# A change to a kernel

A Trainium2 kernel in raw Bass. Each change is traced through the code before it is run; then its result is given, and at the end why.

## The inputs

The reference program's inputs, by name, type and shape:

~~~text
x: float32 [2, 512, 128]
ctx_1024: float32 [2, 154, 128]
L0_xattn_sa_ln_g: float32 [128]
L0_xattn_sa_ln_b: float32 [128]
L0_xattn_sa_in_w: float32 [384, 128]
L0_xattn_sa_in_b: float32 [384]
L0_xattn_sa_out_w: float32 [128, 128]
L0_xattn_sa_out_b: float32 [128]
L0_xattn_ca_q_ln_g: float32 [128]
L0_xattn_ca_q_ln_b: float32 [128]
L0_xattn_ca_kv_ln_g: float32 [128]
L0_xattn_ca_kv_ln_b: float32 [128]
L0_xattn_ca_in_w: float32 [384, 128]
L0_xattn_ca_in_b: float32 [384]
L0_xattn_ca_out_w: float32 [128, 128]
L0_xattn_ca_out_b: float32 [128]
L0_xattn_moe_ln_g: float32 [128]
L0_xattn_moe_ln_b: float32 [128]
L0_xattn_router_w: float32 [8, 128]
L0_xattn_router_b: float32 [8]
L0_xattn_e_fc1_w: float32 [8, 512, 128]
L0_xattn_e_fc1_b: float32 [8, 512]
L0_xattn_e_fc2_w: float32 [8, 128, 512]
L0_xattn_e_fc2_b: float32 [8, 128]
~~~

## The kernel

This version passes the check below. Parts that the changes do not touch are left out, as marked.

~~~python
from contextlib import ExitStack
import concourse.bass as bass
from concourse import mybir
F32 = mybir.dt.float32
F32R = mybir.dt.float32r
BF16 = mybir.dt.bfloat16
I32 = mybir.dt.int32
U32 = mybir.dt.uint32
ALU = mybir.AluOpType
ACT = mybir.ActivationFunctionType
AX = mybir.AxisListType
P = 128
B, S, D = 2, 512, 128
T = 154
H, DH = 16, 8
E, FF = 8, 512
EPS = 1e-5
QT = S // P
FC = FF // P
TB = T - P
G = H // 4
SCALE = float(DH) ** -0.5
Q_PARTS = (0, 0, 1)
K_PARTS = (0, 1, 0)
PRODUCTS = 3
SELF_MAX_ROW = 3
CROSS_MAX_ROW = 11
# ... lines 28 to 30 left out
C_ROUTER = C_FC1_B + E * FC
C_REP_B = C_ROUTER + E
C_REP_LOW_B = C_REP_B + 2 * G
C_LOW = C_REP_LOW_B + 2 * G
C_CROSS = C_LOW + 2
N_COLS = C_CROSS + 1
R_SA_OUT, R_CA_OUT, R_ROUTER = 0, D, 2 * D
N_ROWS = 2 * D + E
SLOTS = 3
REGIONS = 4
PICKS = 2
PLACES = PICKS * S
TILES = PLACES // P
CELLS = TILES + E - 1
DIGITS = 8
WORDS = 2
BITS = 3
FF_BITS, P_BITS, FC_BITS = FF.bit_length() - 1, P.bit_length() - 1, FC.bit_length() - 1
ROW = D + 2
WIDTH = (D, ROW)
HIDDEN = 3
STAGES = 3
OUT_BUFS = 8
SELF_MAX = B * G * 8
SELF_SCORES = B * G * 8
SELF_PV = B * G * 4
WARM_UP = 14
ORDER_OF_STEPS = """
# ... lines 59 to 76 left out
    q:3 scores:67 pv:33 pv:32 oc:8 scores:73 scores:69 oT:10 pv:34 scores:74 pv:35 oT:8 oc:9 scores:75 pv:38-39
    oc:11 oT:9 oT:11 max:86 max:84 osT:2 max:85 max:87 proj:2 neg:13 max:81 max:94 ln:4 mT:13 max:80 max:82-83 hat:4
    scores:81 max:93 scores:79 neg:12 max:95 hT:4 max:92 max:90 mT:12 max:89 router:0 neg:15 max:88 max:91 mT:15
    gates:0 neg:14 scores:80 pv:43 scores:76 pv:42 mT:14 oc:13 scores:87 scores:86 scores:85 place:0 pv:47
    scores:77-78 pv:46 oc:15 gT:0 scores:82 pv:40 oT:13 pv:41 oc:12 scores:84 oT:15 scores:83 scat:0 pv:45 oT:12
    pv:44 oc:14 oT:14 loadx:0 osT:3 proj:3 ln:5 regs:0 stage:0-2 xT:0-1 e1:0-2 hat:5 hT:5 stage:3 e2:0-1 e1:3
    router:1 stage:4-5 e2:2 gates:1 e1:4 stage:6 e1:5 stage:7 e2:3-4 stage:8 place:1 est:0 e1:6 est:1-2 e1:7 est:3
    e2:5 stage:9 e1:8 b2:0 stage:10 e2:6 regs:1 est:4 e2:7 e1:9-10 scat:1 e2:8 stage:11-12 est:5 e2:9 e1:11 e2:10
    est:6 e1:12 e2:11 stage:13 e1:13 est:7 stage:14 e2:12 loadx:1 xT:2 stage:15 est:8 e1:14 est:9 xT:3 e2:13-14
    e1:15 stage:16 est:10 stage:17 est:11-12 e1:16 est:13 stage:18 est:14 pick:0-7 e1:17 e2:15-16 stage:19-20 e1:18 e2:17
    est:15 e1:19 e2:18 e1:20 e2:19 stage:21-22 egat:0 stage:23 e1:21 stage:24 e1:22 stage:25 e2:20 e1:23 est:16
    e2:21 stage:26 est:17 e1:24 est:18 e2:22 est:19 e2:23 est:20 e1:25 e2:24 store:0 e1:26 est:21-22 e2:25 stage:27
    e1:27 e2:26 est:23 stage:28 est:24-26 e1:28 e2:27 stage:29 e1:29 e2:28 est:27-28 e2:29 gT:1 est:29 b2:1 egat:1
    store:1
"""
def make_plan():
    plan = []
    for word in ORDER_OF_STEPS.split():
        kind, _, numbers = word.partition(":")
        first, _, last = numbers.partition("-")
        plan.extend((kind, n) for n in range(int(first), int(last or first) + 1))
    return plan
PLAN = make_plan()
ORDER = {step: sum(s[0] == step[0] for s in PLAN[:n]) for n, step in enumerate(PLAN)}
MISC_KINDS = ("hT", "q", "k", "v", "ctx_T", "ctx_k", "ctx_vA", "ctx_vB", "mT", "oT", "osT", "proj", "router", "gT", "b2", "place",
              "xT")
MISC_USE = {step: n for n, step in enumerate(s for s in PLAN if s[0] in MISC_KINDS)}
def group_of_max(n):
    return n // 8 if n < SELF_MAX else B * G + (n - SELF_MAX) // 4
def maxima_of(g):
    return range(8 * g, 8 * g + 8) if g < B * G else range(SELF_MAX + 4 * (g - B * G), SELF_MAX + 4 * (g - B * G) + 4)
def quad_of_scores(n):
    return n // 8 if n < SELF_SCORES else B * G + (n - SELF_SCORES) // 3
def pv_of_scores(n):
    if n < SELF_SCORES:
        return n // 2
    c, i = (n - SELF_SCORES) // 3, (n - SELF_SCORES) % 3
    return SELF_PV + 2 * c + i // 2
def scores_of_pv(m):
    return [n for n in range(SELF_SCORES + 3 * B * G) if pv_of_scores(n) == m]
def pvs_of_quad(q):
    return range(4 * q, 4 * q + 4) if q < B * G else range(SELF_PV + 2 * (q - B * G), SELF_PV + 2 * (q - B * G) + 2)
def quad_of_pv(m):
    return m // 4 if m < SELF_PV else B * G + (m - SELF_PV) // 2
def first_pv(q):
    return min(pvs_of_quad(q), key=lambda m: ORDER["pv", m])
def last_pv(q):
    return max(pvs_of_quad(q), key=lambda m: ORDER["pv", m])
def region(m):
    return 4 * (ORDER["pv", m] % REGIONS)
def number_slots():
    s_ring, m_ring, ring = {}, {}, []
    for step in PLAN:
        if step[0] in ("scores", "e1"):
            s_ring[step] = len(s_ring)
            ring.append(("s", s_ring[step]))
        elif step[0] in ("max", "qk0", "e2"):
            m_ring[step] = len(m_ring)
            ring.append(("m", m_ring[step]))
    return s_ring, m_ring, ring
S_RING, M_RING, RING = number_slots()
RING_PLACE = {use: n for n, use in enumerate(RING)}
def slot(engine, r):
    return RING_PLACE[engine, r] % SLOTS
def build(nc, x, ctx_in, w_in, w_rep, w_out, cols, rows, fc1_w, fc2_w, fc2_b, out, sorted_rows, expert_rows):
    ctx = ExitStack()
    with ctx:
        def sb(name, shape, dt=F32):
            return ctx.enter_context(nc.sbuf_tensor(name, shape, dt))
        def sem(name):
            return ctx.enter_context(nc.semaphore(name))
# ... lines 148 to 169 left out
        k_part = sb("k_part", [P, 2, S], F32R)
# ... lines 171 to 178 left out
        x_rows = sb("x_rows", [P, B, QT, ROW])
# ... lines 180 to 182 left out
        hT = sb("hT", [P, 2, S])
# ... lines 184 to 187 left out
        oT = sb("oT", [P, S])
# ... lines 189 to 202 left out
        fc1_stage = sb("fc1_stage", [P, STAGES, FF])
        hidden = sb("hidden", [P, 2 * FC, S])
        xT = sb("xT", [P, B, TILES + 1, P])
        spare = hidden[:, HIDDEN:].rearrange("p c s -> p (c s)")
        xs = [spare[:, TILES * WIDTH[0] * b:TILES * (WIDTH[0] * b + WIDTH[b])].rearrange("p (t c) -> p t c", t=TILES)
              for b in range(B)]
        e_out = k_part[:, :, :].bitcast(F32).rearrange("p a (k d) -> p (a k) d", d=D)
        y_sb = q_part[:, :, :].bitcast(F32).rearrange("p a (k d) -> p (a k) d", d=D)
        upper = sb("upper", [P, P], BF16)
        count = sb("count", [P, 16], I32)
        count_f = sb("count_f", [P, 16])
        place = sb("place", [P, TILES + CELLS], I32)
# ... lines 215 to 223 left out
        experts_at = sb("experts_at", [1, B, WORDS], I32)
        at_all = sb("at_all", [P, QT, E])
        at_part = sb("at_part", [P, PICKS, QT, E])
        at_sum = sb("at_sum", [P, PICKS, QT])
        cell_at_part = sb("cell_at_part", [P, PICKS, QT, E])
        at = sb("at", [P, B, PICKS, QT], U32)
        cell_at = sb("cell_at", [P, PICKS, QT], U32)
        pick_gate = sb("pick_gate", [P, B, PICKS, QT])
        row_part = sb("row_part", [P, TILES, E])
        row_expert = sb("row_expert", [P, TILES])
        row_to = sb("row_to", [P, TILES])
# ... lines 235 to 238 left out
        ps_r = ctx.enter_context(nc.psum_tensor("ps_r", [P, SLOTS, 2, 512], F32))
        ps_o = ctx.enter_context(nc.psum_tensor("ps_o", [P, 512], F32))
        ps_x = ctx.enter_context(nc.psum_tensor("ps_x", [P, 512], F32))
# ... lines 242 to 252 left out
        misc_filled, misc_read = sem("misc_filled"), sem("misc_read")
# ... lines 254 to 256 left out
        q_moved = {n: sem(f"q_moved{n}") for n in (1, 2, 3)}
        k_moved, kc_moved = sem("k_moved"), sem("kc_moved")
        diag_ready, pairs_cleared, pairs_ready = sem("diag_ready"), sem("pairs_cleared"), sem("pairs_ready")
        m_filled, m_read = sem("m_filled"), sem("m_read")
        max_split, max_turned = sem("max_split"), sem("max_turned")
        max_moved = [sem(f"max_moved{i}") for i in range(2)]
# ... lines 263 to 265 left out
        o_normed, base_ready, mid_ready = sem("o_normed"), sem("base_ready"), sem("mid_ready")
        logits_shifted, logits_exped, gates_ready = sem("logits_shifted"), sem("logits_exped"), sem("gates_ready")
        counts_ready, upper_ready, chosen_ready = sem("counts_ready"), sem("upper_ready"), sem("chosen_ready")
        spare_ready = sem("spare_ready")
        cells_ready, placed, sent_to = sem("cells_ready"), sem("placed"), sem("sent_to")
        scattered = [sem(f"scattered{b}") for b in range(B)]
        xs_loaded = [[sem(f"xs_loaded{b}{h}") for h in range(2)] for b in range(B)]
        e_ready = sem("e_ready")
        staged = [sem(f"staged{k}") for k in range(STAGES)]
        e_sent = [sem(f"e_sent{k}") for k in range(OUT_BUFS)]
# ... lines 276 to 279 left out
        for step in PLAN:
# ... lines 281 to 284 left out
        def phase_input(p):
            return (x_sb, x_mid, x_out)[p // 2][:, p % 2]
        def product_rows(tile, r, offset, width):
            pitch = tile.shape[1] * tile.shape[2] * (tile.shape[3] if len(tile.shape) == 4 else 1)
            return bass.AP(tensor=tile, offset=r * pitch + offset, ap=[[4 * pitch, 4 * DH], [1, width]]).bitcast(F32)
        def max_row(row, b, g):
            pitch = B * G * S
            return bass.AP(tensor=q_tile, offset=row * pitch + (b * G + g) * S,
                           ap=[[32 * pitch, 4], [1, S]]).bitcast(F32)
        def sends(k, end):
            return sum(n % OUT_BUFS == k for n in range(CELLS, end))
        def load_words(engine, b):
            _, loaded = nc.values_load_multi_w_load_instructions(
                experts_at[0:1, b], engines=(engine,), min_val=0, max_val=(1 << BITS * DIGITS) - 1,
                skip_runtime_bounds_check_because="VectorE sums eight digits of three bits, each under E")
            return loaded
        def expert_times(words, i, bits):
            word, shift = words[i // DIGITS], BITS * (i % DIGITS) - bits
            if shift >= 0:
                return (word >> shift) & (E - 1 << bits)
            return (word & (E - 1 << BITS * (i % DIGITS))) * (1 << -shift)
        block = ctx.enter_context(nc.Block())
        @block.sync
        def _(sp):
# ... lines 309 to 318 left out
            for step in PLAN:
                kind, n = step
                if kind == "q":
# ... lines 322 to 324 left out
                    for g in range(G):
                        for r, part in enumerate(Q_PARTS):
                            sp.dma_start(product_rows(q_tile, r, (n % 2 * G + g) * S, S),
                                         q_part[32 * g:32 * g + 32, part, :].bitcast(F32)).then_inc(q_moved[n], 16)
                elif kind == "k":
                    sp.wait_ge(k_low, ORDER[step] + 1)
                    sp.wait_ge(k_cleared, 1)
                    for g in range(G):
                        for r, part in enumerate(K_PARTS):
                            sp.dma_start(product_rows(k_tile, r, (n * G + g) * S, S),
                                         k_part[32 * g:32 * g + 32, part, :].bitcast(F32)).then_inc(k_moved, 16)
                elif kind == "ctx_k":
                    sp.wait_ge(k_low, 2)
                    sp.wait_ge(kc_cleared, 2)
                    for g in range(G):
                        for r, part in enumerate(K_PARTS):
                            sp.dma_start(product_rows(kc_tile, r, g * B * T, B * T),
                                         k_part[32 * g:32 * g + 32, part, 0:B * T].bitcast(F32)).then_inc(kc_moved, 16)
                elif kind == "mT":
                    o = ORDER[step]
# ... lines 345 to 347 left out
                    for part in range(2):
                        sp.dma_start(max_row(row + 4 * part, b, g),
                                     max_rows[16 * part:16 * part + 16, o % 2]).then_inc(max_moved[o % 2], 16)
                elif kind == "load_fc":
                    if ORDER[step] == 0:
                        sp.wait_ge(m_read, max(M_RING["qk0", g] for g in range(G)) + 1)
                    sp.dma_start(fc2_sb[:, n], fc2_w[:, n]).then_inc(fc_loaded, 16)
                elif kind == "loadx":
                    sp.wait_ge(scattered[n], 16 * PICKS * QT)
                    for h in range(2):
                        sp.dma_start(xs[n][:, 4 * h:4 * h + 4],
                                     sorted_rows[n].rearrange("(t p) c -> p t c", p=P)[:, 4 * h:4 * h + 4]) \
                            .then_inc(xs_loaded[n][h], 16)
                elif kind == "regs":
                    sp.wait_ge(cells_ready, n + 1)
                    words_of[n] = load_words(mybir.EngineType.SP, n)
                    weights_from[n * CELLS] = nc.sync.compute_val(expert_times(words_of[n], 0, FF_BITS))
                elif kind == "stage":
                    if n >= STAGES:
                        sp.wait_ge(s_filled, S_RING["e1", n - STAGES] + 1)
                    sp.dma_start(fc1_stage[:, n % STAGES],
                                 fc1_w.rearrange("d e f -> d (e f)")[:, bass.ds(weights_from[n], FF)]) \
# ... lines 370 to 391 left out
        def _(pool):
            steps = [0]
            def link(ins):
                steps[0] += 1
                ins.then_inc(pool_chain, 1)
                pool.wait_ge(pool_chain, steps[0])
# ... lines 398 to 402 left out
            def clear(part):
# ... lines 404 to 408 left out
                elif part == 2:
# ... lines 410 to 412 left out
                    nc.gpsimd.tensor_scalar(kc_tile[:, :, :], kc_tile[:, :, :].bitcast(F32),
                                            cols_sb[:, C_CROSS:C_CROSS + 1], None, ALU.add).then_inc(kc_cleared, 1)
                    pool.wait_ge(kc_cleared, 2)
                    nc.gpsimd.memset(kc_diag[:, :, :, :].bitcast(F32), 0.0).then_inc(diag_cleared, 1)
                    nc.gpsimd.memset(kc_pairs[:, :, :, :].bitcast(F32), 0.0).then_inc(pairs_cleared, 1)
                else:
# ... lines 419 to 430 left out
                    nc.gpsimd.affine_select(out=upper[:, :], in_=upper[:, :], compare_op=ALU.is_gt, fill=0.0, base=0,
                                            pattern=[[1, P]], channel_multiplier=-1).then_inc(upper_ready, 1)
                    pool.wait_ge(upper_ready, 1)
                    nc.gpsimd.memset(xT[:, :, TILES], 0.0).then_inc(spare_ready, 1)
                    nc.gpsimd.iota(count[:, :], pattern=[[1, 16]], base=0, channel_multiplier=0)
                    link(nc.gpsimd.iota(place[:, :], pattern=[[P, TILES + CELLS]], base=0, channel_multiplier=1))
                    nc.gpsimd.memset(cell_expert[:, CELLS:], 0.0)
                    for i in range(DIGITS):
                        nc.gpsimd.memset(digit[:, :, i:i + 1], float(1 << BITS * i))
                    nc.gpsimd.tensor_copy(count_f[:, :], count[:, :])
                    link(nc.gpsimd.tensor_copy(place_f[:, :], place[:, :]))
                    for b in range(B):
                        ins = nc.gpsimd.tensor_copy(x_rows[:, b, :, D], place_f[:, 0:PICKS * QT:PICKS])
                    ins.then_inc(counts_ready, 1)
                    pool.wait_ge(counts_ready, 1)
            def inverse_std(out_, var, eps_out, size):
                link(nc.gpsimd.tensor_scalar(eps_out, var, EPS, None, ALU.add))
                return nc.gpsimd.tensor_tensor(out_, eps_out, power[0:size, 0:out_.shape[1]], ALU.pow)
            for step in PLAN:
                kind, n = step
                if kind == "ln":
                    pool.wait_ge(var_ready, norms["hat", n] + 1)
                    inverse_std(rstd[:, :], mean_var[:, :, 1], var_eps[:, :], P).then_inc(rstd_ready, 1)
                    pool.wait_ge(rstd_ready, norms["hat", n] + 1)
                elif kind == "ctx_ln":
                    pool.wait_ge(var_ready, norms["ctx_hat", 0] + 1)
# ... lines 457 to 460 left out
                elif kind == "clear":
                    if n == 0:
                        pool.wait_ge(hat_ready, QT * (ORDER["hat", 1] + 1))
                    clear(n)
                elif kind == "kc_diag":
                    pool.wait_ge(kc_moved, 16 * G * len(K_PARTS))
                    pool.wait_ge(diag_cleared, 1)
                    pool.wait_ge(pairs_cleared, 1)
                    for j in range(4):
                        rows_j = slice(32 * j, 32 * j + 32)
                        src = kc_tile[rows_j, :, :].bitcast(F32).rearrange("p g (b t) -> p b g t", b=B)[:, :, :, P:T]
                        nc.gpsimd.tensor_copy(kc_diag[rows_j, :, :, 32 * j:32 * j + TB], src).then_inc(diag_ready, 1)
                        src = kc_tile[rows_j, :, :].bitcast(F32).rearrange("p g (b t) -> p b g t", b=B)
                        nc.gpsimd.tensor_copy(kc_pairs[rows_j, :, :, j % 2 * T:j % 2 * T + T], src) \
                            .then_inc(pairs_ready, 1)
                        pool.wait_ge(diag_ready, j + 1)
                        pool.wait_ge(pairs_ready, j + 1)
                elif kind == "neg":
                    o = ORDER[step]
                    pool.wait_ge(m_read, max(M_RING["max", u] for u in maxima_of(n)) + 1)
                    if o >= 2:
                        pool.wait_ge(misc_filled, MISC_USE[next(s for s in PLAN if s[0] == "mT" and ORDER[s] == o - 2)] + 1)
                    link(nc.gpsimd.tensor_copy(max_part[:, o % 2, 0].bitcast(F32R), row_max[:, n]))
                    nc.gpsimd.tensor_tensor(max_part[:, o % 2, 1].bitcast(F32R), row_max[:, n], max_part[:, o % 2, 0],
                                            ALU.subtract).then_inc(max_split, 1)
                    pool.wait_ge(max_split, o + 1)
                elif kind == "scat":
                    pool.wait_ge(placed, n + 1)
                    for t in range(QT):
                        for k in range(PICKS):
                            nc.gpsimd.indirect_dma_start(
                                sorted_rows[n], bass.IndirectOffsetOnAxis(ap=at[:, n, k, t:t + 1], axis=0),
                                x_rows[:, n, t, 0:WIDTH[n]], None).then_inc(scattered[n], 16)
                elif kind == "pick":
                    t, k = n // PICKS, n % PICKS
                    if n == 0:
                        for buf in range(OUT_BUFS):
                            pool.wait_ge(cell_stored[buf], 16 * len(range(buf, CELLS, OUT_BUFS)))
                        pool.wait_ge(q_moved[3], 16 * G * len(Q_PARTS))
                    nc.gpsimd.indirect_dma_start(
                        y_sb[:, n], None, expert_rows[0],
                        bass.IndirectOffsetOnAxis(ap=cell_at[:, k, t:t + 1], axis=0)).then_inc(y_loaded[0][n // 4], 16)
                elif kind == "est" and n >= CELLS:
                    i = n - CELLS
# ... lines 505 to 507 left out
                    nc.gpsimd.indirect_dma_start(
                        expert_rows[1], bass.IndirectOffsetOnAxis(ap=to[:, i:i + 1], axis=0),
                        e_out[:, n % OUT_BUFS], None).then_inc(e_sent[n % OUT_BUFS], 16)
                elif kind == "osT":
                    b = n % B
# ... lines 513 to 515 left out
                    else:
                        pool.wait_ge(mid_ready, ORDER["proj", n - 2] + 1)
                    pool.wait_ge(rows_loaded, 16)
                    nc.gpsimd.tensor_tensor(dst[:, b], src[:, b],
# ... lines 520 to 524 left out
            def col(c, n=P):
                return cols_sb[0:n, c:c + 1]
# ... lines 527 to 625 left out
        def _(dve):
            steps = [0]
            def link(ins):
                steps[0] += 1
                ins.then_inc(dve_chain, 1)
                dve.wait_ge(dve_chain, steps[0])
            nc.vector.memset(ones_bf[:, :], 1.0).then_inc(ones_ready, 1)
            nc.vector.memset(ps_o[:, :], 0.0).then_inc(o_cleared, 1)
            for step in PLAN:
# ... lines 635 to 750 left out
                elif kind == "gates":
# ... lines 752 to 759 left out
                    link(nc.vector.tensor_reduce(rank[:, n], beats[:, :, :, :], AX.X, ALU.add))
                    nc.vector.tensor_scalar(chosen[:, n], rank[:, n], float(PICKS), None, ALU.is_lt).then_inc(chosen_ready, 1)
                    dve.wait_ge(logits_exped, ORDER[step] + 1)
                    link(nc.vector.scalar_tensor_tensor(out=kept[:, :, :], in0=rank[:, n], scalar=float(PICKS),
# ... lines 764 to 766 left out
                    nc.vector.tensor_tensor(gate[:, n], kept[:, :, :], grec[:, :].unsqueeze(2)
                                            .to_broadcast([P, QT, E]), ALU.mult).then_inc(gates_ready, 1)
                elif kind == "b2":
                    nc.vector.tensor_tensor(x_out[:, n], ps_x[:, :].rearrange("p (t d) -> p t d", t=QT), x_out[:, n],
                                            ALU.add).then_inc(misc_read, 1)
                elif kind == "place":
# ... lines 773 to 783 left out
                    link(ins)
                    expert = count_f[:, 0:E].unsqueeze(1).to_broadcast([P, QT, E])
                    if n == 0:
                        with nc.allow_low_precision(reason="sums of one whole number under 1024 and zeros"):
                            nc.vector.tensor_reduce(at[:, n], at_part[:, :, :, :], AX.X, ALU.add).then_inc(placed, 1)
                        link(nc.vector.scalar_tensor_tensor(out=at_all[:, :, :], in0=expert, scalar=float(P),
                                                            in1=at_all[:, :, :], op0=ALU.mult, op1=ALU.add))
                        for k in range(PICKS):
# ... lines 792 to 796 left out
                    else:
                        nc.vector.tensor_reduce(at_sum[:, :, :], at_part[:, :, :, :], AX.X, ALU.add)
                        link(nc.vector.scalar_tensor_tensor(out=at_all[:, :, :], in0=rank[:, n], scalar=0.0, in1=expert,
                                                            op0=ALU.is_equal, op1=ALU.mult))
                        nc.vector.tensor_copy(at[:, n], at_sum[:, :, :])
                        nc.vector.tensor_reduce(x_rows[:, n, :, D + 1], at_all[:, :, :], AX.X, ALU.add) \
                            .then_inc(placed, 1)
                    link(nc.vector.scalar_tensor_tensor(out=first_cell[:, :], in0=begin[:, n], scalar=1.0 / P,
                                                        in1=count_f[:, 0:E], op0=ALU.mult, op1=ALU.add))
# ... lines 806 to 813 left out
                    with nc.allow_low_precision(reason="sums of eight digits are whole numbers under 2 ** 24"):
                        nc.vector.tensor_reduce(experts_at[:, n], digit_part[:, :, :], AX.X, ALU.add) \
                            .then_inc(cells_ready, 1)
                    dve.wait_ge(gates_ready, ORDER["gates", n] + 1)
                    for k in range(PICKS):
                        ins = nc.vector.scalar_tensor_tensor(out=at_part[:, k], in0=rank[:, n], scalar=float(k),
                                                             in1=gate[:, n], op0=ALU.is_equal, op1=ALU.mult)
                    link(ins)
                    link(nc.vector.tensor_reduce(pick_gate[:, n], at_part[:, :, :, :], AX.X, ALU.add))
                elif kind == "xT":
                    b = n // 2
                    if n == 3:
                        for h in range(2):
                            dve.wait_ge(xs_loaded[b][h], 16)
                        rows_all = place_f[:, 0:TILES].unsqueeze(2).to_broadcast([P, TILES, E - 1])
                        link(nc.vector.tensor_tensor(row_part[:, :, 1:], rows_all,
                                                     begin[:, b, 1:].unsqueeze(1).to_broadcast([P, TILES, E - 1]),
                                                     ALU.is_ge))
                        link(nc.vector.tensor_reduce(row_expert[:, :], row_part[:, :, 1:], AX.X, ALU.add))
                        nc.vector.tensor_tensor(row_cell[:, :], row_expert[:, :], count_f[:, 0:TILES], ALU.add)
                        link(nc.vector.tensor_tensor(row_to[:, :], row_expert[:, :], xs[b][:, :, D + 1], ALU.not_equal))
                        link(nc.vector.scalar_tensor_tensor(out=row_to[:, :], in0=row_to[:, :], scalar=float(P),
                                                            in1=xs[b][:, :, D], op0=ALU.mult, op1=ALU.add))
                        link(nc.vector.tensor_scalar(row_to[:, :], row_to[:, :], place_f[:, TILES:TILES + 1], None,
                                                     ALU.subtract))
                        link(nc.vector.scalar_tensor_tensor(out=row_to[:, :], in0=row_cell[:, :], scalar=-float(P),
# ... lines 840 to 847 left out
                        link(nc.vector.tensor_reduce(to_sum[:, :], to_part[:, :, :], AX.X, ALU.add))
                        nc.vector.tensor_tensor(to[:, :], to_sum[:, :], place_f[:, TILES:], ALU.add).then_inc(sent_to, 1)
                elif kind == "e2":
                    r = M_RING[step]
                    if n == 0:
                        dve.wait_ge(kc_moved, 16 * G * len(K_PARTS))
                    if OUT_BUFS <= n < CELLS + OUT_BUFS:
                        dve.wait_ge(cell_stored[n % OUT_BUFS], 16 * (n // OUT_BUFS))
# ... lines 856 to 861 left out
                elif kind == "egat":
                    dve.wait_ge(misc_read, MISC_USE["b2", n] + 1)
                    for h in range(2):
                        dve.wait_ge(y_loaded[n][h], 64 if n == 0 else 16)
# ... lines 866 to 877 left out
        def _(pe):
# ... lines 879 to 882 left out
            def wait_for_slot(engine, r):
                place = RING_PLACE[engine, r]
                if place >= SLOTS:
                    before, last = RING[place - SLOTS]
                    pe.wait_ge(s_read if before == "s" else m_read, last + 1)
                return place % SLOTS
            def transposes(src, cols_of):
                for t in range(QT):
                    mm = nc.tensor.transpose(ps_x[0:cols_of, t * P:t * P + P], src(t), ident[:, :])
                return mm
            words_of, tile_from, weights_from = {}, {}, {}
            def find_tile(n):
                b, i = n // CELLS, n % CELLS
                tile_from[n] = nc.tensor.compute_val(nc.s_assert_within(
                    i * P - expert_times(words_of[b], i, P_BITS), 0, P * TILES,
                    skip_runtime_bounds_check_because="a cell has at most its own number of experts before it"))
            fc2_at = fc2_sb[:, :, :, :].rearrange("p e c d -> p (e c d)")
            misc_uses = 0
            for step in PLAN:
# ... lines 902 to 932 left out
                elif kind == "k":
                    pe.wait_ge(w_in_loaded, 16)
                    pe.wait_ge(misc_read, MISC_USE["hT", n] + 1)
                    mm = nc.tensor.matmul(ps_x[:, :], w_in_sb[:, 0, D:2 * D], hT[:, n], start=True, stop=True)
                elif kind == "v":
                    pe.wait_ge(w_in_loaded, 16)
                    pe.wait_ge(misc_read, MISC_USE["hT", n] + 1)
                    for c in range(QT):
                        mm = nc.tensor.matmul(ps_x[:, c * D:c * D + D], hT[:, n, c * P:c * P + P],
# ... lines 942 to 947 left out
                elif kind == "ctx_k":
                    pe.wait_ge(misc_read, MISC_USE["ctx_T", 0] + 1)
                    mm = nc.tensor.matmul(ps_x[:, 0:B * T], w_in_sb[:, 1, D:2 * D], ctxT[:, :], start=True, stop=True)
                elif kind == "ctx_vA":
                    pe.wait_ge(misc_read, MISC_USE["ctx_T", 0] + 1)
                    for b in range(B):
                        mm = nc.tensor.matmul(ps_x[:, b * D:b * D + D], ctxT[:, b * T:b * T + P],
                                              w_in_sb[:, 1, 2 * D:3 * D], start=True, stop=True)
                elif kind == "ctx_vB":
                    pe.wait_ge(misc_read, MISC_USE["ctx_T", 0] + 1)
                    for b in range(B):
                        for j in range(4):
# ... lines 960 to 962 left out
                elif kind == "max":
                    r, pair = M_RING[step], n % 2
                    if n < SELF_MAX:
                        b, g, t = n // 32, n % 32 // 8, n % 8 // 2
                        if b == 0:
                            pe.wait_ge(m_read, M_RING["qk0", g] + 1)
                        else:
                            pe.wait_ge(q_moved[1], 16 * G * len(Q_PARTS))
                            pe.wait_ge(k_moved, 16 * G * len(K_PARTS))
                        to = wait_for_slot("m", r)
                        for a in range(2):
# ... lines 974 to 977 left out
                    else:
                        m = n - SELF_MAX
                        b, g, t = m // 16, m % 16 // 4, m % 4
                        pe.wait_ge(q_moved[2 + b], 16 * G * len(Q_PARTS))
                        pe.wait_ge(pairs_ready, 4)
                        to = wait_for_slot("m", r)
                        for a in range(2):
                            rows_a = slice(64 * a, 64 * a + 64)
# ... lines 986 to 994 left out
                elif kind == "scores":
                    r, qd = S_RING[step], quad_of_scores(n)
                    o = ORDER["mT", qd]
                    pe.wait_ge(max_moved[o % 2], 32 * (o // 2 + 1))
                    b, g = qd // G % B, qd % G
                    to = wait_for_slot("s", r)
                    if n >= SELF_SCORES and (n - SELF_SCORES) % 3 == 2:
                        pe.wait_ge(diag_ready, 4)
                        mm = nc.tensor.matmul(ps_r[:, to, 0], kc_diag[:, b, g, :], q_tile[:, b, g, :],
                                              start=True, stop=True)
                    else:
# ... lines 1006 to 1018 left out
                elif kind == "pv":
                    qd = quad_of_pv(n)
                    b, g = qd // G % B, qd % G
                    pe.wait_ge(s_read, max(S_RING["scores", u] for u in scores_of_pv(n)) + 1)
                    first, last = n == first_pv(qd), n == last_pv(qd)
                    if first:
                        if ORDER["oc", qd]:
                            pe.wait_ge(o_copied, ORDER["oc", qd])
                        else:
                            pe.wait_ge(o_cleared, 1)
                    if n < SELF_PV:
                        if first:
                            pe.wait_ge(misc_read, MISC_USE["v", b] + 1)
                            pe.wait_ge(v_cleared, 1)
                        c = n % 4
# ... lines 1034 to 1063 left out
                elif kind == "router":
                    pe.wait_ge(misc_read, MISC_USE["hT", 4 + n] + 1)
                    for t in range(QT):
                        mm = nc.tensor.matmul(ps_x[:, t * E:t * E + E], hT[:, n, t * P:t * P + P],
# ... lines 1068 to 1071 left out
                elif kind == "b2":
                    pe.wait_ge(fc2_b_loaded, 16)
                    pe.wait_ge(misc_read, MISC_USE["gT", n] + 1)
                    for t in range(QT):
                        mm = nc.tensor.matmul(ps_x[:, t * D:t * D + D], gateT[:, t * P:t * P + P], fc2_b_sb[:, :],
# ... lines 1077 to 1093 left out
                    find_tile(n * CELLS)
                elif kind == "xT":
                    b, half = n // 2, n % 2
                    pe.wait_ge(xs_loaded[b][half], 16)
                    mm = transposes(lambda t: xs[b][:, 4 * half + t, 0:D], P)
                elif kind == "e1":
                    b, i, r = n // CELLS, n % CELLS, S_RING[step]
                    pe.wait_ge(staged[n % STAGES], 16 * (n // STAGES + 1))
                    if i % 4 == 0 and i < TILES:
                        pe.wait_ge(misc_read, MISC_USE["xT", 2 * b + i // 4] + 1)
                    place_of = xT[:, b].rearrange("p t c -> p (t c)")[:, bass.ds(tile_from[n], P)]
                    to_slot = wait_for_slot("s", r)
# ... lines 1106 to 1116 left out
                elif kind == "e2":
                    r = M_RING[step]
                    if n == 0:
                        pe.wait_ge(fc_loaded, 16 * E)
                    pe.wait_ge(s_read, S_RING["e1", n] + 1)
                    to_slot = wait_for_slot("m", r)
                    for c in range(FC):
# ... lines 1124 to 1130 left out
def kernel(x, ctx_1024, L0_xattn_sa_ln_g, L0_xattn_sa_ln_b, L0_xattn_sa_in_w, L0_xattn_sa_in_b, L0_xattn_sa_out_w,
# ... lines 1132 to 1139 left out
    def w_in(a):
        return np.asarray(a).T
    def b_in(a):
        a = np.asarray(a)
        return [a[0:D], a[D:2 * D], a[2 * D:]]
    def in_place(a, parts, ones=0.0):
        a = np.asarray(a).reshape(G, 4, DH, -1)
        out = np.zeros((G, 4, DH, 4, a.shape[-1]), a.dtype)
        for r in parts:
            out[:, :, :, r] = a
        out[:, :, :, PRODUCTS] = ones
        return out.reshape(G, P, -1)
# ... lines 1152 to 1156 left out
    cross = np.where(np.arange(P) % 32 % 16 // 8 * (np.arange(P) % 4 == PRODUCTS) * (np.arange(P) % 32 < 16), -1.0, 0.0).astype(sa_w.dtype)
# ... lines 1158 to 1177 left out
    nc = bacc.Bacc("TRN2", target_bir_lowering=False, num_devices=1)
    args = [nc.dram_tensor(k, a.shape, mb.dt.from_np(a.dtype), kind="ExternalInput").ap() for k, a in arrays.items()]
    out = nc.dram_tensor("out", (B, S, D), F32, kind="ExternalOutput").ap()
    sorted_rows = [nc.dram_tensor(f"sorted_rows{b}", (PLACES, WIDTH[b]), F32, kind="Internal").ap() for b in range(B)]
    expert_rows = [nc.dram_tensor(f"expert_rows{b}", (b * PLACES + CELLS * P, D), F32, kind="Internal").ap() for b in range(B)]
    build(nc, *args, out, sorted_rows, expert_rows)
    result = run_bass_kernel_spmd(nc, [arrays], core_ids=[0])
    return result.results[0]["out"]
~~~

## The check

Each version is built for the chip and then run in the instruction-level simulator with its race detector on. The run must end, and the outputs must be finite and agree with the reference within bounds. A version can fail by a data race, a semaphore race, a deadlock, NaN or inf, wrong values, a read of memory that it has not written, or a refusal by the build. The simulator fills memory that was never written with NaN and refuses most reads of bytes that still belong to an earlier tile.

## Change 1, to the kernel above

~~~diff
--- before.py
+++ after.py
@@ -47,10 +47,10 @@
 BITS = 3
 FF_BITS, P_BITS, FC_BITS = FF.bit_length() - 1, P.bit_length() - 1, FC.bit_length() - 1
 ROW = D + 2
-WIDTH = (D, ROW)
 HIDDEN = 3
 STAGES = 3
 OUT_BUFS = 8
+AHEAD = 4 * P
 SELF_MAX = B * G * 8
 SELF_SCORES = B * G * 8
 SELF_PV = B * G * 4
@@ -77,17 +77,17 @@
     q:3 scores:67 pv:33 pv:32 oc:8 scores:73 scores:69 oT:10 pv:34 scores:74 pv:35 oT:8 oc:9 scores:75 pv:38-39
     oc:11 oT:9 oT:11 max:86 max:84 osT:2 max:85 max:87 proj:2 neg:13 max:81 max:94 ln:4 mT:13 max:80 max:82-83 hat:4
     scores:81 max:93 scores:79 neg:12 max:95 hT:4 max:92 max:90 mT:12 max:89 router:0 neg:15 max:88 max:91 mT:15
-    gates:0 neg:14 scores:80 pv:43 scores:76 pv:42 mT:14 oc:13 scores:87 scores:86 scores:85 place:0 pv:47
-    scores:77-78 pv:46 oc:15 gT:0 scores:82 pv:40 oT:13 pv:41 oc:12 scores:84 oT:15 scores:83 scat:0 pv:45 oT:12
-    pv:44 oc:14 oT:14 loadx:0 osT:3 proj:3 ln:5 regs:0 stage:0-2 xT:0-1 e1:0-2 hat:5 hT:5 stage:3 e2:0-1 e1:3
+    gates:0 neg:14 scores:80 pv:43 scores:76 pv:42 mT:14 oc:13 scores:87 scores:86 scores:85 place:0 comes:0-3 pv:47
+    scores:77-78 pv:46 oc:15 gT:0 scores:82 pv:40 oT:13 pv:41 oc:12 scores:84 oT:15 scores:83 pv:45 oT:12 pv:44
+    oc:14 oT:14 osT:3 proj:3 ln:5 regs:0 stage:0-2 xT:0 comes:4-7 xT:1 e1:0-2 hat:5 hT:5 stage:3 e2:0-1 e1:3
     router:1 stage:4-5 e2:2 gates:1 e1:4 stage:6 e1:5 stage:7 e2:3-4 stage:8 place:1 est:0 e1:6 est:1-2 e1:7 est:3
     e2:5 stage:9 e1:8 b2:0 stage:10 e2:6 regs:1 est:4 e2:7 e1:9-10 scat:1 e2:8 stage:11-12 est:5 e2:9 e1:11 e2:10
     est:6 e1:12 e2:11 stage:13 e1:13 est:7 stage:14 e2:12 loadx:1 xT:2 stage:15 est:8 e1:14 est:9 xT:3 e2:13-14
-    e1:15 stage:16 est:10 stage:17 est:11-12 e1:16 est:13 stage:18 est:14 pick:0-7 e1:17 e2:15-16 stage:19-20 e1:18 e2:17
-    est:15 e1:19 e2:18 e1:20 e2:19 stage:21-22 egat:0 stage:23 e1:21 stage:24 e1:22 stage:25 e2:20 e1:23 est:16
-    e2:21 stage:26 est:17 e1:24 est:18 e2:22 est:19 e2:23 est:20 e1:25 e2:24 store:0 e1:26 est:21-22 e2:25 stage:27
-    e1:27 e2:26 est:23 stage:28 est:24-26 e1:28 e2:27 stage:29 e1:29 e2:28 est:27-28 e2:29 gT:1 est:29 b2:1 egat:1
-    store:1
+    e1:15 stage:16 est:10 stage:17 est:11-12 e1:16 est:13 stage:18 est:14 pick:0-7 e1:17 e2:15-16 stage:19-20 e1:18
+    e2:17 est:15 e1:19 e2:18 e1:20 e2:19 stage:21-22 egat:0 stage:23 e1:21 stage:24 e1:22 stage:25 e2:20 e1:23
+    est:16 e2:21 stage:26 est:17 e1:24 est:18 e2:22 est:19 e2:23 est:20 e1:25 e2:24 store:0 e1:26 est:21-22 e2:25
+    stage:27 e1:27 e2:26 est:23 stage:28 est:24-26 e1:28 e2:27 stage:29 e1:29 e2:28 est:27-28 e2:29 gT:1 est:29 b2:1
+    egat:1 store:1
 """
 def make_plan():
     plan = []
@@ -135,6 +135,23 @@
             ring.append(("m", m_ring[step]))
     return s_ring, m_ring, ring
 S_RING, M_RING, RING = number_slots()
+def keys_of_max(n):
+    if n < SELF_MAX:
+        b, g = n // 32, n % 32 // 8
+        return (b, g), (b, "self")
+    b, g = (n - SELF_MAX) // 16, (n - SELF_MAX) % 16 // 4
+    return "cross", (b, "cross"), (b, "cross", g // 2)
+def keys_of_scores(n):
+    rest = n >= SELF_SCORES and (n - SELF_SCORES) % 3 == 2
+    return (quad_of_scores(n), "rest") if rest else (quad_of_scores(n),)
+def first_of(kind, keys):
+    first = {}
+    for step in PLAN:
+        if step[0] == kind:
+            for key in keys(step[1]):
+                first.setdefault(key, step)
+    return first
+FIRST_MAX, FIRST_SCORES = first_of("max", keys_of_max), first_of("scores", keys_of_scores)
 RING_PLACE = {use: n for n, use in enumerate(RING)}
 def slot(engine, r):
     return RING_PLACE[engine, r] % SLOTS
@@ -203,9 +220,7 @@
         fc1_stage = sb("fc1_stage", [P, STAGES, FF])
         hidden = sb("hidden", [P, 2 * FC, S])
         xT = sb("xT", [P, B, TILES + 1, P])
-        spare = hidden[:, HIDDEN:].rearrange("p c s -> p (c s)")
-        xs = [spare[:, TILES * WIDTH[0] * b:TILES * (WIDTH[0] * b + WIDTH[b])].rearrange("p (t c) -> p t c", t=TILES)
-              for b in range(B)]
+        xs = hidden[:, HIDDEN:].rearrange("p c s -> p (c s)")[:, 0:TILES * ROW].rearrange("p (t c) -> p t c", t=TILES)
         e_out = k_part[:, :, :].bitcast(F32).rearrange("p a (k d) -> p (a k) d", d=D)
         y_sb = q_part[:, :, :].bitcast(F32).rearrange("p a (k d) -> p (a k) d", d=D)
         upper = sb("upper", [P, P], BF16)
@@ -224,9 +239,12 @@
         experts_at = sb("experts_at", [1, B, WORDS], I32)
         at_all = sb("at_all", [P, QT, E])
         at_part = sb("at_part", [P, PICKS, QT, E])
-        at_sum = sb("at_sum", [P, PICKS, QT])
+        at_sum, at_0 = sb("at_sum", [P, PICKS, QT]), sb("at_0", [P, 2, PICKS, QT])
+        ahead, ahead_f = sb("ahead", [P, AHEAD], I32), sb("ahead_f", [P, AHEAD])
+        comes_sb = sb("comes_sb", [P, 2, AHEAD])
+        comes = [comes_sb[:, 0], comes_sb[:, 1], k_part[:, 0].bitcast(F32), k_part[:, 1].bitcast(F32)]
         cell_at_part = sb("cell_at_part", [P, PICKS, QT, E])
-        at = sb("at", [P, B, PICKS, QT], U32)
+        at = sb("at", [P, PICKS, QT], U32)
         cell_at = sb("cell_at", [P, PICKS, QT], U32)
         pick_gate = sb("pick_gate", [P, B, PICKS, QT])
         row_part = sb("row_part", [P, TILES, E])
@@ -266,10 +284,10 @@
         o_normed, base_ready, mid_ready = sem("o_normed"), sem("base_ready"), sem("mid_ready")
         logits_shifted, logits_exped, gates_ready = sem("logits_shifted"), sem("logits_exped"), sem("gates_ready")
         counts_ready, upper_ready, chosen_ready = sem("counts_ready"), sem("upper_ready"), sem("chosen_ready")
-        spare_ready = sem("spare_ready")
+        spare_ready, come_ready = sem("spare_ready"), sem("come_ready")
         cells_ready, placed, sent_to = sem("cells_ready"), sem("placed"), sem("sent_to")
-        scattered = [sem(f"scattered{b}") for b in range(B)]
-        xs_loaded = [[sem(f"xs_loaded{b}{h}") for h in range(2)] for b in range(B)]
+        scattered = sem("scattered")
+        xs_loaded = [sem(f"xs_loaded{h}") for h in range(2)]
         e_ready = sem("e_ready")
         staged = [sem(f"staged{k}") for k in range(STAGES)]
         e_sent = [sem(f"e_sent{k}") for k in range(OUT_BUFS)]
@@ -353,11 +371,11 @@
                         sp.wait_ge(m_read, max(M_RING["qk0", g] for g in range(G)) + 1)
                     sp.dma_start(fc2_sb[:, n], fc2_w[:, n]).then_inc(fc_loaded, 16)
                 elif kind == "loadx":
-                    sp.wait_ge(scattered[n], 16 * PICKS * QT)
+                    sp.wait_ge(scattered, 16 * PICKS * QT)
                     for h in range(2):
-                        sp.dma_start(xs[n][:, 4 * h:4 * h + 4],
-                                     sorted_rows[n].rearrange("(t p) c -> p t c", p=P)[:, 4 * h:4 * h + 4]) \
-                            .then_inc(xs_loaded[n][h], 16)
+                        sp.dma_start(xs[:, 4 * h:4 * h + 4],
+                                     sorted_rows.rearrange("(t p) c -> p t c", p=P)[:, 4 * h:4 * h + 4]) \
+                            .then_inc(xs_loaded[h], 16)
                 elif kind == "regs":
                     sp.wait_ge(cells_ready, n + 1)
                     words_of[n] = load_words(mybir.EngineType.SP, n)
@@ -433,11 +451,13 @@
                     pool.wait_ge(upper_ready, 1)
                     nc.gpsimd.memset(xT[:, :, TILES], 0.0).then_inc(spare_ready, 1)
                     nc.gpsimd.iota(count[:, :], pattern=[[1, 16]], base=0, channel_multiplier=0)
+                    nc.gpsimd.iota(ahead[:, :], pattern=[[1, AHEAD]], base=0, channel_multiplier=0)
                     link(nc.gpsimd.iota(place[:, :], pattern=[[P, TILES + CELLS]], base=0, channel_multiplier=1))
                     nc.gpsimd.memset(cell_expert[:, CELLS:], 0.0)
                     for i in range(DIGITS):
                         nc.gpsimd.memset(digit[:, :, i:i + 1], float(1 << BITS * i))
                     nc.gpsimd.tensor_copy(count_f[:, :], count[:, :])
+                    nc.gpsimd.tensor_copy(ahead_f[:, :], ahead[:, :])
                     link(nc.gpsimd.tensor_copy(place_f[:, :], place[:, :]))
                     for b in range(B):
                         ins = nc.gpsimd.tensor_copy(x_rows[:, b, :, D], place_f[:, 0:PICKS * QT:PICKS])
@@ -489,8 +509,8 @@
                     for t in range(QT):
                         for k in range(PICKS):
                             nc.gpsimd.indirect_dma_start(
-                                sorted_rows[n], bass.IndirectOffsetOnAxis(ap=at[:, n, k, t:t + 1], axis=0),
-                                x_rows[:, n, t, 0:WIDTH[n]], None).then_inc(scattered[n], 16)
+                                sorted_rows, bass.IndirectOffsetOnAxis(ap=at[:, k, t:t + 1], axis=0),
+                                x_rows[:, n, t], None).then_inc(scattered, 16)
                 elif kind == "pick":
                     t, k = n // PICKS, n % PICKS
                     if n == 0:
@@ -784,8 +804,7 @@
                     link(ins)
                     expert = count_f[:, 0:E].unsqueeze(1).to_broadcast([P, QT, E])
                     if n == 0:
-                        with nc.allow_low_precision(reason="sums of one whole number under 1024 and zeros"):
-                            nc.vector.tensor_reduce(at[:, n], at_part[:, :, :, :], AX.X, ALU.add).then_inc(placed, 1)
+                        nc.vector.tensor_reduce(at_0[:, 0], at_part[:, :, :, :], AX.X, ALU.add).then_inc(placed, 1)
                         link(nc.vector.scalar_tensor_tensor(out=at_all[:, :, :], in0=expert, scalar=float(P),
                                                             in1=at_all[:, :, :], op0=ALU.mult, op1=ALU.add))
                         for k in range(PICKS):
@@ -798,7 +817,7 @@
                         nc.vector.tensor_reduce(at_sum[:, :, :], at_part[:, :, :, :], AX.X, ALU.add)
                         link(nc.vector.scalar_tensor_tensor(out=at_all[:, :, :], in0=rank[:, n], scalar=0.0, in1=expert,
                                                             op0=ALU.is_equal, op1=ALU.mult))
-                        nc.vector.tensor_copy(at[:, n], at_sum[:, :, :])
+                        nc.vector.tensor_copy(at[:, :, :], at_sum[:, :, :])
                         nc.vector.tensor_reduce(x_rows[:, n, :, D + 1], at_all[:, :, :], AX.X, ALU.add) \
                             .then_inc(placed, 1)
                     link(nc.vector.scalar_tensor_tensor(out=first_cell[:, :], in0=begin[:, n], scalar=1.0 / P,
@@ -820,20 +839,32 @@
                                                              in1=gate[:, n], op0=ALU.is_equal, op1=ALU.mult)
                     link(ins)
                     link(nc.vector.tensor_reduce(pick_gate[:, n], at_part[:, :, :, :], AX.X, ALU.add))
+                elif kind == "comes":
+                    half, t = n // QT, n % QT
+                    if n == 0:
+                        dve.wait_ge(placed, 1)
+                        link(nc.vector.tensor_scalar(at_0[:, 1], at_0[:, 0], float(AHEAD), None, ALU.subtract))
+                    elif n == 2:
+                        dve.wait_ge(kc_moved, 16 * G * len(K_PARTS))
+                    elif n == QT:
+                        dve.wait_ge(misc_filled, MISC_USE["xT", 0] + 1)
+                    link(nc.vector.tensor_scalar(comes[t], ahead_f[:, :], at_0[:, half, 0, t:t + 1], None, ALU.is_equal))
+                    nc.vector.scalar_tensor_tensor(out=comes[t], in0=ahead_f[:, :], scalar=at_0[:, half, 1, t:t + 1],
+                                                   in1=comes[t], op0=ALU.is_equal, op1=ALU.add).then_inc(come_ready, 1)
                 elif kind == "xT":
                     b = n // 2
                     if n == 3:
                         for h in range(2):
-                            dve.wait_ge(xs_loaded[b][h], 16)
+                            dve.wait_ge(xs_loaded[h], 16)
                         rows_all = place_f[:, 0:TILES].unsqueeze(2).to_broadcast([P, TILES, E - 1])
                         link(nc.vector.tensor_tensor(row_part[:, :, 1:], rows_all,
                                                      begin[:, b, 1:].unsqueeze(1).to_broadcast([P, TILES, E - 1]),
                                                      ALU.is_ge))
                         link(nc.vector.tensor_reduce(row_expert[:, :], row_part[:, :, 1:], AX.X, ALU.add))
                         nc.vector.tensor_tensor(row_cell[:, :], row_expert[:, :], count_f[:, 0:TILES], ALU.add)
-                        link(nc.vector.tensor_tensor(row_to[:, :], row_expert[:, :], xs[b][:, :, D + 1], ALU.not_equal))
+                        link(nc.vector.tensor_tensor(row_to[:, :], row_expert[:, :], xs[:, :, D + 1], ALU.not_equal))
                         link(nc.vector.scalar_tensor_tensor(out=row_to[:, :], in0=row_to[:, :], scalar=float(P),
-                                                            in1=xs[b][:, :, D], op0=ALU.mult, op1=ALU.add))
+                                                            in1=xs[:, :, D], op0=ALU.mult, op1=ALU.add))
                         link(nc.vector.tensor_scalar(row_to[:, :], row_to[:, :], place_f[:, TILES:TILES + 1], None,
                                                      ALU.subtract))
                         link(nc.vector.scalar_tensor_tensor(out=row_to[:, :], in0=row_cell[:, :], scalar=-float(P),
@@ -964,9 +995,9 @@
                     r, pair = M_RING[step], n % 2
                     if n < SELF_MAX:
                         b, g, t = n // 32, n % 32 // 8, n % 8 // 2
-                        if b == 0:
+                        if b == 0 and step == FIRST_MAX[b, g]:
                             pe.wait_ge(m_read, M_RING["qk0", g] + 1)
-                        else:
+                        elif b == 1 and step == FIRST_MAX[b, "self"]:
                             pe.wait_ge(q_moved[1], 16 * G * len(Q_PARTS))
                             pe.wait_ge(k_moved, 16 * G * len(K_PARTS))
                         to = wait_for_slot("m", r)
@@ -978,8 +1009,10 @@
                     else:
                         m = n - SELF_MAX
                         b, g, t = m // 16, m % 16 // 4, m % 4
-                        pe.wait_ge(q_moved[2 + b], 16 * G * len(Q_PARTS))
-                        pe.wait_ge(pairs_ready, 4)
+                        if step == FIRST_MAX[b, "cross"]:
+                            pe.wait_ge(q_moved[2 + b], 16 * G * len(Q_PARTS))
+                        if step == FIRST_MAX["cross"]:
+                            pe.wait_ge(pairs_ready, 4)
                         to = wait_for_slot("m", r)
                         for a in range(2):
                             rows_a = slice(64 * a, 64 * a + 64)
@@ -995,11 +1028,13 @@
                 elif kind == "scores":
                     r, qd = S_RING[step], quad_of_scores(n)
                     o = ORDER["mT", qd]
-                    pe.wait_ge(max_moved[o % 2], 32 * (o // 2 + 1))
+                    if step == FIRST_SCORES[qd]:
+                        pe.wait_ge(max_moved[o % 2], 32 * (o // 2 + 1))
                     b, g = qd // G % B, qd % G
                     to = wait_for_slot("s", r)
                     if n >= SELF_SCORES and (n - SELF_SCORES) % 3 == 2:
-                        pe.wait_ge(diag_ready, 4)
+                        if step == FIRST_SCORES["rest"]:
+                            pe.wait_ge(diag_ready, 4)
                         mm = nc.tensor.matmul(ps_r[:, to, 0], kc_diag[:, b, g, :], q_tile[:, b, g, :],
                                               start=True, stop=True)
                     else:
@@ -1094,8 +1129,14 @@
                     find_tile(n * CELLS)
                 elif kind == "xT":
                     b, half = n // 2, n % 2
-                    pe.wait_ge(xs_loaded[b][half], 16)
-                    mm = transposes(lambda t: xs[b][:, 4 * half + t, 0:D], P)
+                    if b == 0:
+                        for t in range(QT):
+                            pe.wait_ge(come_ready, n * QT + t + 1)
+                            mm = nc.tensor.matmul(ps_x[:, 0:AHEAD], x_rows[:, b, t, 0:D], comes[t],
+                                                  start=t == 0, stop=t == QT - 1)
+                    else:
+                        pe.wait_ge(xs_loaded[half], 16)
+                        mm = transposes(lambda t: xs[:, 4 * half + t, 0:D], P)
                 elif kind == "e1":
                     b, i, r = n // CELLS, n % CELLS, S_RING[step]
                     pe.wait_ge(staged[n % STAGES], 16 * (n // STAGES + 1))
@@ -1178,7 +1219,7 @@
     nc = bacc.Bacc("TRN2", target_bir_lowering=False, num_devices=1)
     args = [nc.dram_tensor(k, a.shape, mb.dt.from_np(a.dtype), kind="ExternalInput").ap() for k, a in arrays.items()]
     out = nc.dram_tensor("out", (B, S, D), F32, kind="ExternalOutput").ap()
-    sorted_rows = [nc.dram_tensor(f"sorted_rows{b}", (PLACES, WIDTH[b]), F32, kind="Internal").ap() for b in range(B)]
+    sorted_rows = nc.dram_tensor("sorted_rows", (PLACES, ROW), F32, kind="Internal").ap()
     expert_rows = [nc.dram_tensor(f"expert_rows{b}", (b * PLACES + CELLS * P, D), F32, kind="Internal").ap() for b in range(B)]
     build(nc, *args, out, sorted_rows, expert_rows)
     result = run_bass_kernel_spmd(nc, [arrays], core_ids=[0])
~~~

### Trace

1. Hunks in order.
- Constants: `WIDTH` goes, `AHEAD = 4 * P` = 512 comes.
- Plan: `scat:0` and `loadx:0` go; `comes:0-3` follows `place:0`; `comes:4-7` lies between `xT:0` and `xT:1`.
- `keys_of_max`, `keys_of_scores`, `first_of`: tables of first steps.
- `xs`: one view, floats 0 to 1040 of `hidden[:, HIDDEN:]`.
- New `at_0`, `ahead`, `ahead_f`, `comes_sb`; `comes[2]`, `comes[3]` alias `k_part`; `at` loses its batch axis.
- Semaphores: `come_ready` new, `scattered` single, `xs_loaded` per half.
- SP `loadx`, Pool iota and copy, Pool `scat`, DVE `place`, DVE `comes`, DVE `xT`.
- PE `max` and `scores` wait only at first steps; PE `xT` for b=0 becomes four matmuls.
- `sorted_rows` becomes one DRAM tensor.

2. Does the matmul produce the old layout? The old `transposes` put tile t as [D, 128 places] at columns t*128. The new one takes stationary `x_rows[:, b, t, 0:D]` ([128 tokens, 128]) and moving `comes[t]` ([128 tokens, 512]), giving [D, 512 places]. All four t land in one 2 KiB bank, `start` at t=0 and `stop` at t=3. A full bank of fp32 is exactly 512 columns. Each place is claimed by one (token, pick), so each column holds one row times 1.0 plus zeros. The layout matches.

3. Are the indicators right? `at_0[:, 0]` is [P, 2, 4], the reduce of `at_part` [P, 2, 4, 8] over X, the numbers formerly cast to U32. For half 0, `ahead_f` (0..511) is compared with at; for half 1 with at - 512. A place of 700 gives no match in half 0 and column 188 in half 1. A place of 30 gives -482 in half 1, no match. Pick 0 writes by `is_equal`, pick 1 is added. A token's two picks differ in place, so values stay 0 or 1. The scalars `at_0[:, half, k, t:t + 1]` are fp32 [P, 1]. The output is fp32 too, so this reduce no longer needs `allow_low_precision`.

4. Same-engine hazards on DVE. The reduce increments `placed`; `comes:0` waits `placed` >= 1 and links the subtract. In each step the `tensor_scalar` is linked before the in-place `scalar_tensor_tensor` reads `comes[t]`. The Vector page of the Trainium skill warns that program order alone leaves such a read stale; both links are there. `placed` has only DVE increments, and the remaining Pool wait is `placed` >= 2 at `scat:1`.

5. Handshake of `come_ready`. DVE increments once per comes step: 1..4, then 5..8. PE at `xT:0` waits 1, 2, 3, 4; at `xT:1` waits 5, 6, 7, 8. Could `comes:4` overwrite `comes[0]` while PE still reads? It waits `MISC_USE["xT", 0] + 1`, met by the last matmul of `xT:0`; matmuls complete in program order, so all four buffers are free. Steps 5 to 7 come behind that same wait.

6. Can this lock? PE `xT:0` needs `comes:0-3`, which DVE reaches right after `place:0`, needing only `placed` and the old `kc_moved`. DVE `comes:4` needs PE `xT:0`, which needs nothing later from DVE. PE `xT:1` needs `comes:4-7` and the evacuation of `xT:0`, and `xT:0` precedes `comes:4` in the plan. No cycle.

7. Are the `k_part` bytes free for `comes[2]`? Its earlier readers on SP are the k and ctx_k DMAs. ctx_k waits `k_low` >= 2, the second and last split; `comes:2` waits `kc_moved` for 16 * 4 * 3 = 192, the full count, so the ctx_k data has been read. The k DMAs must precede the ctx_k split's overwrite of the same tensor, whose wait is among lines left out. `comes:3` follows on the same engine.

8. The other end: `e_out` is also `k_part`. DVE `e2:0` writes piece 0, which is inside `comes[2]`. Can PE still be reading it at `xT:1`? The evacuation of e2:0 needs PE's e2:0 product, issued after `xT:1` on PE and completed after it. The line with that wait is left out, but a copy of that product must have it. The later pieces follow in the same way.

9. Is `x_rows[:, 0, t, 0:D]` written before PE reads? The writer is in left-out lines. These rows feed the router's transposes or sit beside them, and `come_ready` follows `placed`, `gates` and `router:0`. The old Pool scatter read the same bytes behind `placed` alone, and `come_ready` inherits `placed`. Column D+1, unwritten for b=0, is outside 0:D.

10. `ahead_f`: Pool iota writes `ahead`, the linked iota of `place` follows, then the copy. Every Q7 core serves its own 16 partitions for all of these, and the link waits for a later Pool instruction to finish on all cores, hence after the earlier one. `counts_ready` is raised later still, and DVE must already be behind it for `count_f` in `place:0`; that wait is in a left-out line. 0..511 is exact in fp32.

11. Scatter for n=1. `at[:, :, :]` [P, 2, 4] gets `at_sum`; Pool reads `at[:, k, t:t + 1]` after `placed` >= 2. Source `x_rows[:, 1, t]` has 130 columns, as does `sorted_rows`. Eight DMAs give 128 = 16 * 2 * 4, what SP waits for. All 1024 rows are written. Loads of tiles 0-3 and 4-7 raise `xs_loaded[0]` and `xs_loaded[1]` to 16 each; PE and DVE wait for 16.

12. `xs` now lies at spare floats 0..1039 of 2560, where the b=0 view was. b=0 no longer uses it. The hidden rings of e1 appear to stay in the first `HIDDEN` rows. The size fits.

13. Waits only at firsts. For `max` b=0, the key (0, g) keeps one `qk0` wait for every g. For b=1, one wait on `q_moved[1]` and `k_moved` precedes all others on PE. For cross, (b, "cross") keeps `q_moved[2 + b]`, and "cross" keeps `pairs_ready`. For `scores`, the quad key is returned for rest steps as well, so whichever score of quad qd comes first waits for its `max_moved`. `first_of` walks the same `PLAN` as PE, and these counters only rise. `wait_for_slot` stays per step. Nothing is lost.

14. Does removing `scat:0` take an order away from Pool? `pick` reads `cell_at`, written in `place:0`. Pool waits `placed` >= 2 at `scat:1`, which is before `pick:0`, and DVE linked work stands between. Closed by that wait.

15. Space: `ahead` 2048 + `ahead_f` 2048 + `comes_sb` 4096 + `at_0` 64 - 32 bytes, about 8 KiB per partition. The full total cannot be formed because many tensors are left out. This stays a residual risk.

16. Weighing. No certain fault is met. The riskiest new access is the 512-column write over `k_part`, closed in front by `dve.wait_ge(kc_moved, 16 * G * len(K_PARTS))` and behind by PE order ahead of e2:0. Reuse of `comes` is closed by `dve.wait_ge(misc_filled, MISC_USE["xT", 0] + 1)`. What remains open is the SBUF total and the unseen lines. The forecast is that the version passes.

Verdict before the run: it passes the check (chance of passing: 86 in 100).

### Result

The version passed the check.

## Why change 1 passed

A near version deadlocked:

~~~text
DeadlockException: Deadlock detected!
simulate(): machine quiescent with 17 timeline(s) still parked — deadlock:
  core 0 I-1261: parked on SemWait { wait: SyncWait { sync_type: semaphore, id: 148, ant_name: Some("s_filled"), wait_mode: sem_ge_imm, wait_value: Some(88), wait_reg: None }, receive_overhead_ns: 4 }
  core 0 I-216: parked on SemWait { wait: SyncWait { sync_type: semaphore, id: 148, ant_name: Some("s_filled"), wait_mode: sem_ge_imm, wait_value: Some(89), wait_reg: None }, receive_overhead_ns: 0 }
[cut]
~~~

From that version to this one:

~~~diff
--- before.py
+++ after.py
@@ -78,14 +78,15 @@
     oc:11 oT:9 oT:11 max:86 max:84 osT:2 max:85 max:87 proj:2 neg:13 max:81 max:94 ln:4 mT:13 max:80 max:82-83 hat:4
     scores:81 max:93 scores:79 neg:12 max:95 hT:4 max:92 max:90 mT:12 max:89 router:0 neg:15 max:88 max:91 mT:15
-    gates:0 neg:14 scores:80 pv:43 scores:76 pv:42 mT:14 oc:13 scores:87 scores:86 scores:85 place:0 comes:0-7 pv:47
+    gates:0 neg:14 scores:80 pv:43 scores:76 pv:42 mT:14 oc:13 scores:87 scores:86 scores:85 place:0 comes:0-3 pv:47
     scores:77-78 pv:46 oc:15 gT:0 scores:82 pv:40 oT:13 pv:41 oc:12 scores:84 oT:15 scores:83 pv:45 oT:12 pv:44
-    oc:14 oT:14 osT:3 proj:3 ln:5 regs:0 stage:0-2 xT:0-1 e1:0-2 hat:5 hT:5 stage:3 e2:0-1 e1:3 router:1 stage:4-5
-    e2:2 gates:1 e1:4 stage:6 e1:5 stage:7 e2:3-4 stage:8 place:1 est:0 e1:6 est:1-2 e1:7 est:3 e2:5 stage:9 e1:8
-    b2:0 stage:10 e2:6 regs:1 est:4 e2:7 e1:9-10 scat:1 e2:8 stage:11-12 est:5 e2:9 e1:11 e2:10 est:6 e1:12 e2:11
-    stage:13 e1:13 est:7 stage:14 e2:12 loadx:1 xT:2 stage:15 est:8 e1:14 est:9 xT:3 e2:13-14 e1:15 stage:16 est:10
-    stage:17 est:11-12 e1:16 est:13 stage:18 est:14 pick:0-7 e1:17 e2:15-16 stage:19-20 e1:18 e2:17 est:15 e1:19
-    e2:18 e1:20 e2:19 stage:21-22 egat:0 stage:23 e1:21 stage:24 e1:22 stage:25 e2:20 e1:23 est:16 e2:21 stage:26
-    est:17 e1:24 est:18 e2:22 est:19 e2:23 est:20 e1:25 e2:24 store:0 e1:26 est:21-22 e2:25 stage:27 e1:27 e2:26
-    est:23 stage:28 est:24-26 e1:28 e2:27 stage:29 e1:29 e2:28 est:27-28 e2:29 gT:1 est:29 b2:1 egat:1 store:1
+    oc:14 oT:14 osT:3 proj:3 ln:5 regs:0 stage:0-2 xT:0 comes:4-7 xT:1 e1:0-2 hat:5 hT:5 stage:3 e2:0-1 e1:3
+    router:1 stage:4-5 e2:2 gates:1 e1:4 stage:6 e1:5 stage:7 e2:3-4 stage:8 place:1 est:0 e1:6 est:1-2 e1:7 est:3
+    e2:5 stage:9 e1:8 b2:0 stage:10 e2:6 regs:1 est:4 e2:7 e1:9-10 scat:1 e2:8 stage:11-12 est:5 e2:9 e1:11 e2:10
+    est:6 e1:12 e2:11 stage:13 e1:13 est:7 stage:14 e2:12 loadx:1 xT:2 stage:15 est:8 e1:14 est:9 xT:3 e2:13-14
+    e1:15 stage:16 est:10 stage:17 est:11-12 e1:16 est:13 stage:18 est:14 pick:0-7 e1:17 e2:15-16 stage:19-20 e1:18
+    e2:17 est:15 e1:19 e2:18 e1:20 e2:19 stage:21-22 egat:0 stage:23 e1:21 stage:24 e1:22 stage:25 e2:20 e1:23
+    est:16 e2:21 stage:26 est:17 e1:24 est:18 e2:22 est:19 e2:23 est:20 e1:25 e2:24 store:0 e1:26 est:21-22 e2:25
+    stage:27 e1:27 e2:26 est:23 stage:28 est:24-26 e1:28 e2:27 stage:29 e1:29 e2:28 est:27-28 e2:29 gT:1 est:29 b2:1
+    egat:1 store:1
 """
 def make_plan():
~~~

The tightest place is the second use of `comes[0]` to `comes[3]`. At `comes:4`, DVE runs `dve.wait_ge(misc_filled, MISC_USE["xT", 0] + 1)`, so PE must have finished `xT:0`. The rule comes from the code: each engine walks `PLAN` in order, so everything PE needs from DVE up to `xT:0` must stand before `comes:4`. Here `xT:0 comes:4-7 xT:1` does that, and `comes:0-3` need nothing from `xT:0`. The first four matmuls wait for `come_ready` 1 to 4, the next four for 5 to 8.

The near version had `place:0 comes:0-7 pv:47`. DVE then stopped at `comes:4` with its part of every later step undone, while `xT:0` stood many steps further on for PE. Which of those steps first held PE is not printed: the DVE code for `oT` and `proj` is in lines left out.

The message fits. There are 64 + 24 = 88 scores, so `s_filled` 88 means the last score, `scores:83` in the plan. The value 89 is `e1:0`, likely SP's wait at `stage:3`. PE completed neither. If the engine that waits for 88 waits score by score, 87 had arrived, so PE had passed `pv:40` and `scores:84` and likely stood at `oT:15` or `scores:83`. The message does not name the PE and DVE pair.

On a chip. No chip run of this version is shown, and a pass in the simulator leaves that open.

The trace in hindsight. Steps 5 and 6 decided it: the reuse wait and the absence of a cycle. Step 6 did not walk the `pv`, `oc` and `oT` steps between `comes:3` and `xT:0`, which is where the near version locked, so the pass was reached without testing the most fragile placement.

Step 12 is false in "where the b=0 view was": that view held 8 * 128 = 1024 floats, 0 to 1023, while the new one holds 1040.

Steps 7, 8, 9, 10 and 12 leaned on left-out lines or a guess. The pass settles, for the build and simulator only, the space doubt of step 15, and shows no race reported over `k_part`, `x_rows` or `ahead_f`.

To carry over. When a step in a shared plan gains a wait on another engine's later step, check that everything the other engine needs from this engine before that step is placed ahead of the wait.
